# A change to a kernel

A Trainium2 kernel in raw Bass for eight cores. Each change is traced through the code before it is run; then its result is given, and at the end why.

## The inputs

From the reference program:

~~~python
kernel_name = 'mk_sandwich_d1_jaxref_2048_d97cb2'
~~~

The reference program's inputs, by name, type and shape, before any split over the cores:

~~~text
L0_attn_x: float32 [2, 8192, 2048]
L0_attn_q_a_w: float32 [2048, 1536]
L0_attn_q_a_ln_w: float32 [1536]
L0_attn_q_b_w: float32 [1536, 3072]
L0_attn_kv_a_w: float32 [2048, 576]
L0_attn_kv_a_ln_w: float32 [512]
L0_attn_kv_b_w: float32 [512, 4096]
L0_attn_o_w: float32 [2048, 2048]
L0_ffn_SU_ug: float32 [2048]
L0_ffn_SU_dp: float32 [8192]
L0_ffn_Wscale_ug: float32 [16384]
L0_ffn_Wscale_dp: float32 [2048]
L0_ffn_W_up: float32 [8192, 2048]
L0_ffn_W_gate: float32 [8192, 2048]
L0_ffn_W_down: float32 [2048, 8192]
~~~

## The kernel

This version passes the check below. Parts that the changes do not touch are left out, as marked.

~~~python
import contextlib
import math
import numpy as np
import ml_dtypes
import concourse.bass as bass
import concourse.mybir as mybir
from concourse.bass_utils import run_bass_kernel_spmd
F32 = mybir.dt.float32
BF16 = mybir.dt.bfloat16
AF = mybir.ActivationFunctionType
ALU = mybir.AluOpType
AX = mybir.AxisListType
D = 2048
H = 16
QK = 192
VD = 128
# ... lines 17 to 27 left out
T = 8192
OWN = T // 4
NT = OWN // 128
NKT = T // 128
NCH = OWN // 512
# ... lines 33 to 37 left out
def build_program():
    nc = bass.Bass("TRN2", target_bir_lowering=False)
    def din(name, shape, dt):
        return nc.dram_tensor(name, shape, dt, kind="ExternalInput")
    x_own = din("x_own", [OWN, D], F32)
# ... lines 43 to 72 left out
    ospill = nc.dram_tensor("ospill", [H * VD, OWN], BF16)
    x2d = nc.dram_tensor("x2d", [OWN, D], F32)
    zd = nc.dram_tensor("zd", [INTER, OWN], BF16)
    wdp = nc.dram_tensor("wdp", [INTER, D], BF16)
    with contextlib.ExitStack() as ctx:
        def sbuf(name, shape, dt):
            return ctx.enter_context(nc.sbuf_tensor(name, shape, dt))
        def sem(name):
            return ctx.enter_context(nc.semaphore(name))
        AR1 = sbuf("AR1", [128, 24576], F32)
        AR2 = sbuf("AR2", [128, 24576], F32)
        def v32(ar, off, n):
            return ar[:, off:off + n]
        def vbf(ar, off, n):
            return ar.ap().bitcast(BF16)[:, 2 * off:2 * off + n]
        onesb = sbuf("onesb", [128, 128], BF16)
        identb = sbuf("identb", [128, 128], BF16)
# ... lines 90 to 95 stand in the diff
        upsc_cols = sbuf("upsc_cols", [128, 64], F32)
        wscg_cols = sbuf("wscg_cols", [128, 64], F32)
        m64 = sbuf("m64", [128, 128], BF16)
        bns8 = sbuf("bns8", [128, 192], F32)
        mv8 = sbuf("mv8", [128, 16], F32)
        rst8 = sbuf("rst8", [128, 16], F32)
        nmr8 = sbuf("nmr8", [128, 8], F32)
        wqc_sb = sbuf("wqc_sb", [128, 12], F32)
        wkvc_sb = sbuf("wkvc_sb", [128, 4], F32)
        suug_sb = sbuf("suug_sb", [128, 16], F32)
        bnst = sbuf("bnst", [128, 24], F32)
        mvt = sbuf("mvt", [128, 2], F32)
        rstdt = sbuf("rstdt", [128, 4], F32)
        sstat = sbuf("sstat", [128, 16], F32)
        fc = sbuf("fc", [128, 5], F32)
# ... lines 111 to 114 left out
        g1 = ctx.enter_context(nc.psum_tensor("g1", [128, 1024], F32))
        g2 = ctx.enter_context(nc.psum_tensor("g2", [128, 1024], F32))
        g34 = ctx.enter_context(nc.psum_tensor("g34", [128, 1024], F32))
        g5 = ctx.enter_context(nc.psum_tensor("g5", [128, 512], F32))
        g6 = ctx.enter_context(nc.psum_tensor("g6", [128, 512], F32))
        g3 = g34.ap()[:, 0:512]
        g4 = g34.ap()[:, 512:1024]
        psA = g34.ap().bitcast(BF16)[:, 0:1024]
        psB = g34.ap().bitcast(BF16)[:, 1024:2048]
# ... lines 124 to 126 left out
        def stage_end(e, n):
            e.drain().then_inc(s_stage, 1)
            e.wait_ge(s_stage, ENGINES * n)
        def transposes16(e, src, ident, done):
            for j in range(16):
                t = e.transpose((psA if j < 8 else psB)[:, (j % 8) * 128:(j % 8) * 128 + 128],
                                src[:, j * 128:(j + 1) * 128], ident[:, :])
            t.then_inc(done, 1)
        def bn_stats4(e, src, done):
            for j in range(4):
                e.bn_stats(out=bnst[:, j * 6:(j + 1) * 6], in_=src[:, j * 512:(j + 1) * 512])
            e.drain()
            e.bn_aggr(out=mvt[:, 0:2], in_=bnst[:, :]).then_inc(done, 1)
        def ln_rstd(e, done):
            e.activation(out=rstdt[:, 0:1], in_=mvt[:, 1:2], func=AF.Ln, bias=fc[:, 0:1])
            e.drain()
            e.activation(out=rstdt[:, 1:2], in_=rstdt[:, 0:1], func=AF.Exp,
                         scale=-0.5).then_inc(done, 1)
        def evict16(e, dst, done):
            e.copy(out=dst[:, 0:1024], in_=psA[:, :])
            e.drain()
            e.copy(out=dst[:, 1024:2048], in_=psB[:, :]).then_inc(done, 1)
# ... lines 149 to 151 left out
        def const_sp(e):
            for dst, src in ((onesb, ones_bf), (identb, ident_bf), (identf, ident_f32),
                             (h128f, h128), (wqc_sb, wq_cols), (wkvc_sb, wkv_cols),
                             (suug_sb, su_ug_cols), (m64, m64_in), (fc, fconst)):
                e.dma_start(out=dst[:, :], in_=src.ap()).then_inc(s_const, 16)
# ... lines 157 to 159 left out
        def const_dve(e):
            e.wait_ge(s_const, 16 * N_CONST)
            e.memset(onesf[:, :], 1.0)
            e.drain()
            e.tensor_tensor(out=upsc_cols[:, :], in0=upsc_cols[:, :], in1=colscr[:, 0:64],
                            op=ALU.mult)
# ... lines 166 to 171 stand in the diff
            e.drain()
        qaw_bf = vbf(AR1, 0, 16 * 1536)
        qan_own = vbf(AR1, 12288, 12 * OWN)
        qan3 = qan_own.rearrange("p (c t) -> p c t", c=12)
        qatmp = v32(AR2, 4096, 1536)
        ln1tm = vbf(AR2, 5632, 2048)
        ln1fm = vbf(AR2, 6656, 2048)
        sqscr = v32(AR2, 7680, 512)
# ... lines 180 to 188 left out
        def a_sp(e):
            for i in range(NT):
                if i >= 2:
                    e.wait_ge(a_ln, i - 1)
                e.dma_start(out=AR2[:, (i % 2) * 2048:(i % 2) * 2048 + 2048],
                            in_=x_own[i * 128:(i + 1) * 128, :]).then_inc(a_x[i % 2], 16)
        def a_dve(e):
            for i in range(NT):
                xt = AR2[:, (i % 2) * 2048:(i % 2) * 2048 + 2048]
# ... lines 198 to 200 left out
                e.tensor_scalar(out=ln1tm, in0=xt, scalar1=mvt[:, 0:1], scalar2=rstdt[:, 1:2],
                                op0=ALU.subtract, op1=ALU.mult).then_inc(a_ln, 1)
                e.wait_ge(a_tmp, i + 1)
                for k3 in range(3):
# ... lines 205 to 208 left out
                    e.drain()
                e.tensor_tensor(out=sstat[:, 3:4], in0=sstat[:, 0:1], in1=sstat[:, 1:2], op=ALU.add)
                e.drain()
                e.tensor_tensor(out=sstat[:, 4:5], in0=sstat[:, 3:4], in1=sstat[:, 2:3],
                                op=ALU.add).then_inc(a_ssq, 1)
                e.wait_ge(a_qrstd, i + 1)
                e.tensor_scalar(out=ln1tm[:, 0:1536], in0=qatmp, scalar1=rstdt[:, 2:3],
                                scalar2=None, op0=ALU.mult).then_inc(a_qan, 1)
        def a_act(e):
            e.wait_ge(s_const, 16 * N_CONST)
            for i in range(NT):
# ... lines 220 to 226 left out
                e.drain()
                e.copy(out=qatmp[:, 1024:1536], in_=ps4[:, :]).then_inc(a_tmp, 1)
                e.wait_ge(a_ssq, i + 1)
                e.activation(out=rstdt[:, 3:4], in_=sstat[:, 4:5], func=AF.Ln, scale=1.0 / QL,
                             bias=fc[:, 1:2])
                e.drain()
                e.activation(out=rstdt[:, 2:3], in_=rstdt[:, 3:4], func=AF.Exp, scale=-0.5,
                             bias=fc[:, 2:3]).then_inc(a_qrstd, 1)
# ... lines 235 to 237 left out
                e.drain()
                e.copy(out=qan3[:, 8:12, i * 128:(i + 1) * 128],
                       in_=psB[:, 0:512].rearrange("p (c t) -> p c t", c=4)).then_inc(a_qev, 1)
# ... lines 241 to 285 left out
        def b_sync(e):
# ... lines 287 to 304 left out
            e.wait_ge(b_sp, 32 * NCH)
        def b_pe(e):
            def tail(t):
                e.wait_ge(b_rope, t + 1)
                if t > 0:
                    e.wait_ge(b_tev, t)
                for h in range(16):
                    e.transpose(psTn[:, h * 128:(h + 1) * 128],
                                qtm[t % 2][:, h * 192:h * 192 + 128], identb[:, :])
                for p in range(8):
                    m = e.transpose(psTr[:, p * 128:(p + 1) * 128],
                                    qrt[t % 2][:, p * 128:(p + 1) * 128], identb[:, :])
                m.then_inc(b_tp, 1)
            e.wait_ge(b_fold, 1)
            for t in range(NT):
                for half in range(2):
                    if t > 0 or half > 0:
                        e.wait_ge(b_ev, 2 * t + half)
# ... lines 323 to 334 left out
            e.transpose(g5[0:16, 0:128], colscr[:, 64:80], identf[:, :]).then_inc(b_t1, 1)
            e.wait_ge(b_m2, 1)
            e.transpose(g6[0:1, 0:16], colscr[0:16, 80:81], identf[0:16, 0:16]).then_inc(b_t2, 1)
        def b_act(e):
            def tail(t):
                if t % 4 == 0 and t > 0:
                    e.wait_ge(b_sp, 32 * (t // 4))
                e.wait_ge(b_tp, t + 1)
                tau = t % 4
                e.copy(out=qstn.rearrange("p (h t) -> p h t", h=16)[:, :, tau * 128:(tau + 1) * 128],
                       in_=psTn[:, :].rearrange("p (h t) -> p h t", h=16))
                e.copy(out=qstr.rearrange("p (h t) -> p h t", h=8)[:, :, tau * 128:(tau + 1) * 128],
                       in_=psTr[:, 0:1024].rearrange("p (h t) -> p h t", h=8)).then_inc(b_tev, 1)
# ... lines 348 to 365 left out
        def b_dve(e):
# ... lines 367 to 372 left out
            for t in range(NT):
# ... lines 374 to 379 left out
                ct, st = [x.rearrange("p (h d) -> p h d", h=16) for x in cs_sl[t % 2]]
# ... lines 381 to 439 left out
        def dec_at(i, half):
            if i < 5:
                return []
            wd, part = (i - 5) // 4, (i - 5) % 4
# ... lines 444 to 449 left out
        def c_sp(e):
            def load(i):
                if i >= 3:
                    e.wait_ge(c_ln, i - 2)
                e.dma_start(out=xk[i % 3], in_=x_batch[i * 128:(i + 1) * 128, :]
                            ).then_inc(c_x[i % 3], 16)
# ... lines 456 to 467 left out
            for i in range(NKT + 5):
                if i + 2 < NKT:
                    load(i + 2)
                if i >= 6 and (i - 6) % 4 == 1:
                    wd = (i - 6) // 4
# ... lines 473 to 481 left out
            def stats(i):
                e.wait_ge(c_x[i % 3], 16 * (i // 3 + 1))
                for j in range(4):
                    e.bn_stats(out=bnst[:, j * 6:(j + 1) * 6], in_=xk[i % 3][:, j * 512:(j + 1) * 512])
                e.drain()
                e.bn_aggr(out=bns8[:, (i % 2) * 2:(i % 2) * 2 + 2], in_=bnst[:, :]).then_inc(c_bn, 1)
# ... lines 488 to 559 left out
        def c_act(e):
            def rstd(i):
# ... lines 562 to 567 left out
                e.activation(out=bns8[:, 8 + i % 2:9 + i % 2], in_=bns8[:, 10:11], func=AF.Exp,
                             scale=-0.5).then_inc(c_rstd, 1)
            def t_evict(i):
                if i >= 2:
                    e.wait_ge(c_mm, i - 1)
                e.wait_ge(c_tp, i + 1)
                e.copy(out=ln1fmK[i % 2][:, 0:1024], in_=psA[:, :])
                e.copy(out=ln1fmK[i % 2][:, 1024:2048], in_=psB[:, :]).then_inc(c_fm, 1)
            def dec_evict(wd, g):
# ... lines 577 to 586 left out
                else:
                    tau, hg = (g - 16) // 4, (g - 16) % 4
# ... lines 589 to 591 left out
            def lt_evict(i):
                e.wait_ge(c_ktp, i + 1)
                wd, tau = i // 4, i % 4
# ... lines 595 to 606 left out
            for i in range(NKT + 5):
# ... lines 608 to 615 left out
                if i < NKT:
                    e.wait_ge(c_ssq, i + 1)
                    e.activation(out=bns8[:, 11:12], in_=bns8[:, 4 + i % 2:5 + i % 2], func=AF.Ln,
                                 bias=fc[:, 1:2])
# ... lines 620 to 624 left out
                    e.activation(out=kvc_tm[i % 2], in_=psKA[:, :], func=AF.Copy,
                                 scale=bns8[:, 12:13]).then_inc(c_kvc, 1)
# ... lines 627 to 630 left out
        def c_pe(e):
            def tr(i):
                e.wait_ge(c_ln, i + 1)
                if i > 0:
                    e.wait_ge(c_fm, i)
                transposes16(e, ln1tmK[i % 2], identb, c_tp)
            def dec(wd, g):
# ... lines 638 to 643 left out
                for cc in range(4):
# ... lines 645 to 648 left out
                    else:
                        tau, hg = (g - 16) // 4, (g - 16) % 4
# ... lines 651 to 811 left out
        def d_act(e):
            def den(u):
                s = den_slot(u)
                e.wait_ge(d_sc, s + 1)
                e.activation(out=lnd, in_=psS[s % 3][:, 0:512], func=AF.Ln,
                             scale=2.0 ** DEN_LOG2).then_inc(d_exp, 1)
                e.drain()
                if u >= 2:
                    e.wait_ge(d_out, u - 1)
                e.activation(out=rec[u % 2], in_=lnd, func=AF.Exp, scale=-1.0,
                             bias=fc[:, 4:5]).then_inc(d_rec, 1)
            for u, (h, w) in enumerate(UNITS):
                for kg in range(KSTEPS[w]):
# ... lines 825 to 829 left out
                    e.activation(out=exp2[n % NX][:, :, c0:512], in_=psS2[s % 3][:, :, c0:512],
                                 func=AF.Exp, bias=nbias[:, h:h + 1]).then_inc(d_exp, 1)
# ... lines 832 to 834 left out
        def d_dve(e):
# ... lines 836 to 843 left out
            for u, (h, w) in enumerate(UNITS):
                acc, acc2 = dacc[u % 2], dacc2[u % 2]
                for kg in range(KSTEPS[w]):
# ... lines 847 to 849 left out
                    if kg >= 8 * w:
                        r = kg % 2
                        e.tensor_tensor(out=x[:, :, c0:c0 + 128], in0=x[:, :, c0:c0 + 128],
                                        in1=maskT[:, r * 256:(r + 1) * 256].rearrange(
                                            "p (s q) -> p s q", s=2), op=ALU.mult).then_inc(d_msk, 1)
                        e.drain()
                    if kg == 0:
                        e.tensor_copy(out=acc, in_=expS[n % NX]).then_inc(d_acc, 1)
                    else:
                        e.tensor_tensor(out=acc2[:, :, c0:512], in0=acc2[:, :, c0:512],
                                        in1=x[:, :, c0:512], op=ALU.add).then_inc(d_acc, 1)
                    e.drain()
# ... lines 862 to 865 left out
                e.tensor_tensor(out=dsum, in0=acc[:, 0:512], in1=acc[:, 512:1024], op=ALU.add)
                e.drain()
                e.tensor_copy(out=dhi[u % 2], in_=dsum)
                e.drain()
# ... lines 870 to 1081 stand in the diff
        psF = [g5, g6]
        h_w = [sem(f"h_w{s}") for s in range(4)]
        h_wd = [sem("h_wd0"), sem("h_wd1")]
        h_wsc = sem("h_wsc")
        h_gate, h_up, h_silu, h_mid = sem("h_gate"), sem("h_up"), sem("h_silu"), sem("h_mid")
# ... lines 1087 to 1089 left out
        def folds_at(f, w):
            if w > 1 or f == 0:
                return []
            if f == NF - 1:
                return [(f - 1 + w, q) for q in range(4)]
            return [(f - 1, 2 * w), (f - 1, 2 * w + 1)]
        def h_ring_load(e, f):
            for k in range(2):
                if f >= 2:
                    e.wait_ge(h_up, 4 * (f - 1))
                e.dma_start(out=ring[(2 * f + k) % 4][:, :], in_=wug[(2 * f + k) * 128:
# ... lines 1101 to 1106 stand in the diff
            for f in range(NF):
                if f >= 2:
                    h_ring_load(e, f)
                    e.wait_ge(h_f, 4 * (f - 1))
                e.dma_start(out=wdf[f % 2][:, :], in_=wdn[f * 128:(f + 1) * 128, :]
                            ).then_inc(h_wd[f % 2], 16)
        def h_pe(e):
            def had(n):
                e.wait_ge(h_mid, n + 1)
                if n >= 2:
                    e.wait_ge(h_yev, n - 1)
                e.matmul(psY[n % 2][:, :], h128b_sb[:, :], mid[n % 2][:, :], start=True, stop=True
                         ).then_inc(h_y, 1)
# ... lines 1120 to 1150 left out
        def h_act(e):
            def evict(n):
                f, w = n // NCH, n % NCH
                if w == 0 and f > ZRES:
                    e.wait_ge(h_zst[0], 16 * (f - ZRES))
                if w == 2 and f > 0:
                    e.wait_ge(h_zst[1], 16 * f)
                dst = zst[w // 2] if (w >= 2 or f >= ZRES) else zc[f]
# ... lines 1159 to 1161 left out
            for n in range(NF * NCH):
# ... lines 1163 to 1166 left out
                e.activation(out=sg[n % 2][:, :], in_=psG[n % 2], func=AF.Silu,
                             scale=wscg_cols[:, f:f + 1]).then_inc(h_silu, 1)
# ... lines 1169 to 1171 left out
        def h_dve(e):
            def fold_evict(f, q):
# ... lines 1174 to 1176 left out
                e.scalar_tensor_tensor(out=wdo[f % 2][:, q * 512:(q + 1) * 512],
                                       in0=psF[q % 2][:, :], scalar=math.sqrt(0.5),
                                       in1=wsc_bc[:, q * 512:(q + 1) * 512],
                                       op0=ALU.mult, op1=ALU.mult).then_inc(h_fev, 1)
            e.wait_ge(h_wsc, 16)
            for n in range(NF * NCH):
# ... lines 1183 to 1189 left out
                e.scalar_tensor_tensor(out=mid[n % 2][:, :], in0=psU[n % 2],
                                       scalar=upsc_cols[:, f:f + 1], in1=sg[n % 2][:, :],
                                       op0=ALU.mult, op1=ALU.mult).then_inc(h_mid, 1)
        def h_sp(e):
            e.dma_start(out=wsc_bc[:, :], in_=wsc_dp_bc.ap()).then_inc(h_wsc, 16)
            def fold_store(f):
                e.wait_ge(h_fev, 4 * f + 4)
                e.dma_start(out=wdp[f * 128:(f + 1) * 128, :], in_=wdo[f % 2][:, :]
                            ).then_inc(h_wst[f % 2], 16)
            for f in range(NF):
                if f > 0:
                    fold_store(f - 1)
                if f == NF - 1:
                    fold_store(f)
                if f >= ZRES:
                    e.wait_ge(h_yev, NCH * f + 2)
                    e.dma_start(out=zd[f * 128:(f + 1) * 128, 0:1024], in_=zst[0][:, :]
                                ).then_inc(h_zst[0], 16)
# ... lines 1208 to 1217 stand in the diff
        i_w = [sem(f"i_w{s}") for s in range(4)]
        NZ0 = (NF - ZRES) // 4
        i_z = [sem(f"i_z{s}") for s in range(4)]
        i_mm, i_acc, i_ev, i_bs = sem("i_mm"), sem("i_acc"), sem("i_ev"), sem("i_bs")
        i_bn, i_rstd, i_nmr, i_nrm, i_x3 = (sem("i_bn"), sem("i_rstd"), sem("i_nmr"), sem("i_nrm"),
# ... lines 1223 to 1232 left out
        def i_sp(e):
            for k in range(8 * NS):
                g, aq = k // NS, k % NS
                if k == 0:
                    e.wait_ge(h_up, 4 * (NF - 1))
                    e.wait_ge(h_wst[0], 16 * (NF // 2))
                    e.wait_ge(h_wst[1], 16 * (NF // 2))
                elif k == 2:
                    e.wait_ge(h_up, 4 * NF)
                elif k >= 4:
                    wait_slot_used(e, k - 4)
                e.dma_start(out=ring[k % 4].rearrange("p (a o) -> p a o", a=4),
                            in_=wdp.ap().rearrange("(b a) o -> b a o", a=64)[
                                :, aq * 4:(aq + 1) * 4, (g % 4) * 512:(g % 4 + 1) * 512]
                            ).then_inc(i_w[k % 4], 16)
        def i_pool(e):
            e.wait_ge(h_up, 4 * NF)
            e.wait_ge(h_zst[0], 16 * (NF - ZRES))
            for s in range(NZ0):
# ... lines 1252 to 1258 stand in the diff
            e.wait_ge(h_y, NF * NCH)
            e.wait_ge(h_zst[1], 16 * NF)
            e.dma_start(out=xt[0][:, :], in_=x2d[0:128, :]).then_inc(i_x2, 16)
            for s in range(NS):
# ... lines 1263 to 1269 stand in the diff
                                "(a p) t -> p a t", p=128)).then_inc(i_z[q % 4], 16)
            for t in range(8):
                e.wait_ge(i_x3, t + 1)
                e.dma_start(out=out[t * 128:(t + 1) * 128, :], in_=xt[1][:, :]).then_inc(i_out, 16)
                if t < 7:
                    e.dma_start(out=xt[0][:, :], in_=x2d[(t + 1) * 128:(t + 2) * 128, :]
                                ).then_inc(i_x2, 16)
            for t in range(8):
# ... lines 1278 to 1280 left out
                e.dma_start(out=xq[t][:, :], in_=x2d[(8 + t) * 128:(9 + t) * 128, :]
# ... lines 1282 to 1286 left out
            e.wait_ge(i_out, 16 * NT)
        def i_pe(e):
# ... lines 1289 to 1294 left out
            e.wait_ge(h_fev, 4 * NF)
            e.wait_ge(h_yev, 4 * NF)
# ... lines 1297 to 1320 left out
        def i_act(e):
            def tail(j):
                t = j % 8
                e.wait_ge(i_bn, j + 1)
                e.activation(out=rst8[:, t:t + 1], in_=mv8[:, 2 * t + 1:2 * t + 2], func=AF.Ln,
                             bias=fc[:, 0:1])
                e.drain()
                e.activation(out=rst8[:, 8 + t:9 + t], in_=rst8[:, t:t + 1], func=AF.Exp,
                             scale=-0.5).then_inc(i_rstd, 1)
                dst = xt[1] if j < 8 else xt[j % 2]
                e.wait_ge(i_nmr, j + 1)
                if 0 < j < 8:
                    e.wait_ge(i_out, 16 * j)
                elif j == 8:
                    e.wait_ge(i_x3, 8)
                elif j == 9:
                    e.wait_ge(i_out, 16 * 8)
                elif j > 9:
                    e.wait_ge(i_x3, j - 1)
                e.activation(out=dst[:, :], in_=stash[t][:, :], func=AF.Identity,
                             scale=rst8[:, 8 + t:9 + t], bias=nmr8[:, t:t + 1]).then_inc(i_nrm, 1)
            e.wait_ge(h_zst[1], 16 * NF)
# ... lines 1343 to 1352 left out
        def i_dve(e):
            def tail(j):
                t = j % 8
                e.bn_aggr(out=mv8[:, 2 * t:2 * t + 2], in_=bns8[:, t * 24:(t + 1) * 24]
                          ).then_inc(i_bn, 1)
                e.wait_ge(i_rstd, j + 1)
                e.scalar_tensor_tensor(out=nmr8[:, t:t + 1], in0=mv8[:, 2 * t:2 * t + 1], scalar=-1.0,
                                       in1=rst8[:, 8 + t:9 + t], op0=ALU.mult, op1=ALU.mult
                                       ).then_inc(i_nmr, 1)
                if j < 8:
                    e.wait_ge(i_x2, 16 * (j + 1))
                    dst, nrm, res = xt[1], xt[1], xt[0]
                else:
                    e.wait_ge(i_xq[t % 2], 16 * (t // 2 + 1))
                    dst, nrm, res = xq[t], xt[j % 2], xq[t]
                e.wait_ge(i_nrm, j + 1)
                e.tensor_tensor(out=dst[:, :], in0=nrm[:, :], in1=res[:, :], op=ALU.add
                                ).then_inc(i_x3, 1)
            for g in range(8):
# ... lines 1372 to 1375 left out
                if g % 4 == 3:
                    e.drain()
                    for t in range(8):
                        tail((g // 4) * 8 + t)
        with nc.Block() as block:
            @block.tensor
            def _(e):
                a_pe(e)
                stage_end(e, 1)
                b_pe(e)
                stage_end(e, 2)
                c_pe(e)
                stage_end(e, 3)
                d_pe(e)
# ... lines 1390 to 1397 stand in the diff
            def _(e):
                a_act(e)
                stage_end(e, 1)
                b_act(e)
                stage_end(e, 2)
                c_act(e)
                stage_end(e, 3)
                d_act(e)
# ... lines 1406 to 1413 stand in the diff
            def _(e):
                const_dve(e)
                a_dve(e)
                stage_end(e, 1)
                b_dve(e)
                stage_end(e, 2)
                c_dve(e)
                stage_end(e, 3)
                d_dve(e)
# ... lines 1423 to 1430 stand in the diff
            def _(e):
                a_pool(e)
                stage_end(e, 1)
                b_pool(e)
# ... lines 1435 to 1445 stand in the diff
            def _(e):
                const_sp(e)
                a_sp(e)
                stage_end(e, 1)
                b_sync(e)
                stage_end(e, 2)
                c_sp(e)
                stage_end(e, 3)
                d_sp(e)
# ... lines 1455 to 1462 stand in the diff
def _host_inputs(inputs):
    x = np.ascontiguousarray(np.asarray(inputs["L0_attn_x"], dtype=np.float32)
                             .reshape(2 * T, D))
    q_a_w = np.ascontiguousarray(inputs["L0_attn_q_a_w"], dtype=np.float32)
# ... lines 1467 to 1545 left out
~~~

## The check

Each version is built for the chip and then run in the instruction-level simulator with its race detector on. The run must end, and the outputs must be finite and agree with the reference within bounds. A version can fail by a data race, a semaphore race, a deadlock, NaN or inf, wrong values, a read of memory that it has not written, or a refusal by the build. The simulator fills memory that was never written with NaN and refuses most reads of bytes that still belong to an earlier tile.

## Change 1, to the kernel above

~~~diff
--- before.py
+++ after.py
@@ -90,6 +90,7 @@
         identf = sbuf("identf", [128, 128], F32)
         h128f = sbuf("h128f", [128, 128], F32)
         hsu_sb = sbuf("hsu_sb", [128, 16 * 128], BF16)
+        hsun_sb = sbuf("hsun_sb", [128, 12 * 128], BF16)
         h128b_sb = sbuf("h128b_sb", [128, 128], BF16)
         colscr = sbuf("colscr", [128, 256], F32)
         rowscr = sbuf("rowscr", [16, 512], F32)
@@ -166,6 +167,10 @@
             for c in range(16):
                 e.tensor_scalar(out=hsu_sb[:, c * 128:(c + 1) * 128], in0=h128f[:, :],
                                 scalar1=suug_sb[:, c:c + 1], scalar2=1.0 / math.sqrt(2048.0),
+                                op0=ALU.mult, op1=ALU.mult)
+            for c in range(4, 16):
+                e.tensor_scalar(out=hsun_sb[:, (c - 4) * 128:(c - 3) * 128], in0=h128f[:, :],
+                                scalar1=suug_sb[:, c:c + 1], scalar2=-1.0 / math.sqrt(2048.0),
                                 op0=ALU.mult, op1=ALU.mult)
             e.tensor_scalar(out=h128b_sb[:, :], in0=h128f[:, :], scalar1=0.125,
                             scalar2=None, op0=ALU.mult).then_inc(s_folded, 1)
@@ -870,212 +875,222 @@
                 e.tensor_tensor(out=dlo[u % 2], in0=dsum, in1=dhi[u % 2], op=ALU.subtract
                                 ).then_inc(d_hl, 1)
             finish(NU - 1)
-        NW2 = OWN // 256
-        oww = vbf(AR1, 0, 16 * 2048)
-        ohw = [vbf(AR1, 16384 + s * 2048, 16 * 256) for s in range(2)]
-        aofb = [v32(AR2, 12288, 4096), v32(AR2, 16384, 4096)]
-        atm2 = [v32(AR2, 4096, 2048), v32(AR1, 20480, 2048)]
-        lnout = v32(AR2, 6144, 2048)
-        x2t = [v32(AR2, 8192 + s * 2048, 2048) for s in range(2)]
+        oww = vbf(AR2, 5120, 16 * 2048)
+        h_sb = vbf(AR1, 0, 16 * OWN)
+        xres = [v32(AR1, 16384 + s * 2048, 2048) for s in range(2)]
+        aon = v32(AR1, 20480, 2048)
+        oT = [vbf(AR1, 22528 + s * 1024, 2048) for s in range(2)]
+        ln3fm = [vbf(AR2, s * 2048, 16 * 256) for s in range(2)]
+        ln3tm = vbf(AR2, 4096, 2048)
+        fA = [v32(AR2, 21504 + s * 256, 256) for s in range(2)]
+        fB = [v32(AR2, 22016 + s * 256, 256) for s in range(4)]
+        psE = [g1.ap()[:, 0:512], g1.ap()[:, 512:1024], g2.ap()[:, 0:512], g2.ap()[:, 512:1024]]
+        psT = psA
+        psH = [g4, g5.ap(), g6.ap()]
+        st1, mv1, rs1, nm1 = (bns8[:, 0:24], bns8[:, 24:26], bns8[:, 28:29], bns8[:, 30:31])
+        st2, mv2, rs2 = bns8[:, 32:56], bns8[:, 56:58], bns8[:, 60:61]
+        lt1, lt2 = bns8[:, 62:63], bns8[:, 63:64]
         e_ow = sem("e_ow")
         e_oh = [sem("e_oh0"), sem("e_oh1")]
         e_xb = [sem("e_xb0"), sem("e_xb1")]
-        e_mm, e_ev, e_tp, e_at = sem("e_mm"), sem("e_ev"), sem("e_tp"), sem("e_at")
-        e_bn, e_rstd, e_ln, e_x2 = sem("e_bn"), sem("e_rstd"), sem("e_ln"), sem("e_x2")
+        e_mm, e_bn, e_rstd, e_nrm, e_x2 = (sem("e_mm"), sem("e_bn"), sem("e_rstd"), sem("e_nrm"),
+                                           sem("e_x2"))
+        e_bn2, e_rstd2, e_ln, e_tp, e_tev = (sem("e_bn2"), sem("e_rstd2"), sem("e_ln"), sem("e_tp"),
+                                             sem("e_tev"))
+        e_hm, e_hev, e_hb, e_h = sem("e_hm"), sem("e_hev"), sem("e_hb"), sem("e_h")
         e_st = [sem("e_st0"), sem("e_st1")]
-        def psdc(dc):
-            if dc < 8:
-                return (g1, g2)[dc // 4], (dc % 4) * 256
-            return (g3, g4, g5, g6)[(dc - 8) // 2], ((dc - 8) % 2) * 256
-        def e_pool(e):
+        NWH = OWN // 256
+        def h_group(it, dc):
+            if dc not in (1, 2) or it < 3:
+                return None
+            wd, g = (it - 3) // 2, (it - 3) % 2 * 2 + dc - 1
+            return (wd, g) if wd < NWH else None
+        def e_pool_early(e):
             e.dma_start(out=oww.rearrange("p (c n) -> p c n", c=16),
                         in_=o_w.ap().rearrange("(c p) n -> p c n", p=128)).then_inc(e_ow, 16)
+        def e_pool(e):
+            for t in range(NT):
+                if t >= 2:
+                    e.wait_ge(e_mm, 4 * (t - 1))
+                e.dma_start(out=oT[t % 2].rearrange("p (hh t) -> p hh t", hh=16),
+                            in_=ospill[:, :].rearrange("(hh p) t -> p hh t", p=128)[
+                                :, :, t * 128:(t + 1) * 128]).then_inc(e_oh[t % 2], 16)
         def e_sp(e):
-            def load_heads(w):
-                if w >= 2:
-                    e.wait_ge(e_mm, w - 1)
-                e.dma_start(out=ohw[w % 2].rearrange("p (hh t) -> p hh t", hh=16),
-                            in_=ospill[:, :].rearrange("(hh p) t -> p hh t", p=128)[
-                                :, :, w * 256:(w + 1) * 256]).then_inc(e_oh[w % 2], 16)
-            def residual(w):
-                for tau in range(2):
-                    i = w * 2 + tau
-                    if i >= 1:
-                        e.wait_ge(e_x2, i)
-                    e.dma_start(out=AR2[:, (w % 2) * 2048:(w % 2) * 2048 + 2048],
-                                in_=x_own[i * 128:(i + 1) * 128, :]).then_inc(e_xb[w % 2], 16)
-                    e.wait_ge(e_x2, i + 1)
-                    e.dma_start(out=x2d[i * 128:(i + 1) * 128, :], in_=x2t[w % 2][:, :]
-                                ).then_inc(e_st[w % 2], 16)
-            load_heads(0)
-            for w in range(NW2):
-                if w + 1 < NW2:
-                    load_heads(w + 1)
-                if w > 0:
-                    residual(w - 1)
-            residual(NW2 - 1)
-            e.wait_ge(e_st[0], 16 * NW2)
-            e.wait_ge(e_st[1], 16 * NW2)
+            def load(t):
+                if t >= 2:
+                    e.wait_ge(e_st[t % 2], 16 * (t // 2))
+                    e.wait_ge(e_ln, t - 1)
+                e.dma_start(out=xres[t % 2], in_=x_own[t * 128:(t + 1) * 128, :]
+                            ).then_inc(e_xb[t % 2], 16)
+            load(0)
+            load(1)
+            for t in range(NT):
+                e.wait_ge(e_x2, t + 1)
+                e.dma_start(out=x2d[t * 128:(t + 1) * 128, :], in_=xres[t % 2]
+                            ).then_inc(e_st[t % 2], 16)
+                if t + 2 < NT:
+                    load(t + 2)
+            e.wait_ge(e_st[0], 16 * (NT // 2))
+            e.wait_ge(e_st[1], 16 * (NT // 2))
         def e_pe(e):
-            def tail(w):
-                for tau in range(2):
-                    i = 2 * w + tau
-                    if tau == 0:
-                        e.wait_ge(e_ev, min(w + 2, NW2))
-                    if i > 0:
-                        e.wait_ge(e_at, i)
-                    for dc in range(16):
-                        t = e.transpose((g1 if dc < 8 else g2)[:, (dc % 8) * 128:(dc % 8) * 128 + 128],
-                                        aofb[w % 2][:, dc * 256 + tau * 128:dc * 256 + (tau + 1) * 128],
-                                        identf[:, :])
-                    t.then_inc(e_tp, 1)
+            def tr(t, half):
+                e.wait_ge(e_ln, t + 1)
+                if 2 * t + half > 0:
+                    e.wait_ge(e_tev, 2 * t + half)
+                for j in range(8):
+                    m = e.transpose(psT[:, j * 128:(j + 1) * 128],
+                                    ln3tm[:, (half * 8 + j) * 128:(half * 8 + j + 1) * 128],
+                                    identb[:, :])
+                m.then_inc(e_tp, 1)
+            def had(wd, g):
+                if g == 0:
+                    e.wait_ge(e_tev, 4 * (wd + 1))
+                for i in range(4):
+                    n = (wd * 4 + g) * 4 + i
+                    if n >= 3 and (n - 3) % 2 == 1:
+                        e.wait_ge(e_hev, (n - 3) // 2 + 1)
+                    elif n >= 3:
+                        e.wait_ge(e_hb, (n - 3) // 2 + 1)
+                    for k in range(4):
+                        c = 4 * k + i
+                        minus = bin(g & k).count("1") % 2
+                        lhs = hsun_sb[:, (c - 4) * 128:(c - 3) * 128] if minus else \
+                            hsu_sb[:, c * 128:(c + 1) * 128]
+                        m = e.matmul(psH[n % 3][:, 0:256], lhs,
+                                     ln3fm[wd % 2][:, c * 256:(c + 1) * 256],
+                                     start=(k == 0), stop=(k == 3))
+                    m.then_inc(e_hm, 1)
             e.wait_ge(e_ow, 16)
-            for w in range(NW2):
-                if w > 0:
-                    e.wait_ge(e_ev, w)
-                if w > 1:
-                    e.wait_ge(e_at, 2 * (w - 1))
-                if w > 0:
-                    for _ in range(16):
-                        e.matmul(g1[:, 0:512], onesb[:, :], hsu_sb[:, 0:512], start=True, stop=True)
-                e.wait_ge(e_oh[w % 2], 16 * (w // 2 + 1))
-                for dc in range(16):
-                    pst, col = psdc(dc)
-                    for hh in range(16):
-                        m = e.matmul(pst[:, col:col + 256],
-                                     oww[:, hh * 2048 + dc * 128:hh * 2048 + (dc + 1) * 128],
-                                     ohw[w % 2][:, hh * 256:(hh + 1) * 256],
-                                     start=(hh == 0), stop=(hh == 15))
-                m.then_inc(e_mm, 1)
-                if w > 0:
-                    tail(w - 1)
-            tail(NW2 - 1)
+            for it in range(NT + 3):
+                for dc in range(4):
+                    if it < NT:
+                        if dc == 0:
+                            e.wait_ge(e_oh[it % 2], 16 * (it // 2 + 1))
+                        if it > 0:
+                            e.wait_ge(e_nrm, 4 * (it - 1) + dc + 1)
+                        for hh in range(16):
+                            m = e.matmul(psE[dc], oT[it % 2][:, hh * 128:(hh + 1) * 128],
+                                         oww[:, hh * 2048 + dc * 512:hh * 2048 + (dc + 1) * 512],
+                                         start=(hh == 0), stop=(hh == 15))
+                        m.then_inc(e_mm, 1)
+                    if dc == 0 and 2 <= it < NT + 2:
+                        tr(it - 2, 1)
+                    if h_group(it, dc):
+                        had(*h_group(it, dc))
+                    if dc == 3 and 1 <= it < NT + 1:
+                        tr(it - 1, 0)
         def e_act(e):
-            def tail(w):
-                for tau in range(2):
-                    i = 2 * w + tau
-                    e.wait_ge(e_tp, i + 1)
-                    if i >= 2:
-                        e.wait_ge(e_ln, i - 1)
-                    e.copy(out=atm2[tau][:, 0:1024], in_=g1[:, :])
+            def t_evict(t, half):
+                wd = t // 2
+                if t % 2 == 0 and half == 0 and wd >= 2:
+                    e.wait_ge(e_hm, 16 * (wd - 1))
+                e.wait_ge(e_tp, 2 * t + half + 1)
+                e.copy(out=ln3fm[wd % 2].rearrange("p (c t) -> p c t", c=16)[
+                           :, half * 8:(half + 1) * 8, (t % 2) * 128:(t % 2) * 128 + 128],
+                       in_=psT[:, :].rearrange("p (c t) -> p c t", c=8)).then_inc(e_tev, 1)
+            def h_evict(wd, g):
+                for p in range(2):
+                    j = (wd * 4 + g) * 2 + p
+                    if j >= 2:
+                        e.wait_ge(e_hb, j - 1)
+                    e.wait_ge(e_hm, 2 * j + 2)
+                    e.copy(out=fA[j % 2], in_=psH[(2 * j + 1) % 3][:, 0:256]).then_inc(e_hev, 1)
+            for it in range(NT + 3):
+                if 2 <= it < NT + 2:
+                    t_evict(it - 2, 1)
+                if h_group(it, 1):
+                    h_evict(*h_group(it, 1))
+                if 1 <= it < NT + 1:
+                    t = it - 1
+                    e.wait_ge(e_bn2, t + 1)
+                    e.activation(out=lt2, in_=mv2[:, 1:2], func=AF.Ln, bias=fc[:, 0:1])
                     e.drain()
-                    e.copy(out=atm2[tau][:, 1024:2048], in_=g2[:, :]).then_inc(e_at, 1)
-                    e.wait_ge(e_bn, i + 1)
-                    ln_rstd(e, e_rstd)
-            for w in range(NW2):
-                e.wait_ge(e_mm, w + 1)
-                a = aofb[w % 2]
-                e.copy(out=a[:, 0:1024], in_=g1[:, :])
-                e.copy(out=a[:, 1024:2048], in_=g2[:, :])
-                e.copy(out=a[:, 2048:2560], in_=g3[:, :])
-                e.copy(out=a[:, 2560:3072], in_=g4[:, :])
-                e.copy(out=a[:, 3072:3584], in_=g5[:, :])
+                    e.activation(out=rs2, in_=lt2, func=AF.Exp, scale=-0.5).then_inc(e_rstd2, 1)
+                if h_group(it, 2):
+                    h_evict(*h_group(it, 2))
+                if it < NT:
+                    e.wait_ge(e_bn, it + 1)
+                    e.activation(out=lt1, in_=mv1[:, 1:2], func=AF.Ln, bias=fc[:, 0:1])
+                    e.drain()
+                    e.activation(out=rs1, in_=lt1, func=AF.Exp, scale=-0.5).then_inc(e_rstd, 1)
+                    e.drain()
+                    if it > 0:
+                        e.wait_ge(e_x2, it)
+                    for dc in range(4):
+                        e.activation(out=aon[:, dc * 512:(dc + 1) * 512], in_=psE[dc], func=AF.Copy,
+                                     scale=rs1).then_inc(e_nrm, 1)
+                if 1 <= it < NT + 1:
+                    t_evict(it - 1, 0)
+        def e_dve(e):
+            def stats(t, dc):
+                e.wait_ge(e_mm, 4 * t + dc + 1)
+                e.bn_stats(out=st1[:, dc * 6:(dc + 1) * 6], in_=psE[dc])
+            def butterfly(wd, g):
+                for p in range(2):
+                    j = (wd * 4 + g) * 2 + p
+                    even = psH[(2 * j) % 3][:, 0:256]
+                    e.wait_ge(e_hev, j + 1)
+                    e.tensor_tensor(out=fB[2 * p], in0=even, in1=fA[j % 2], op=ALU.add)
+                    e.tensor_tensor(out=fB[2 * p + 1], in0=even, in1=fA[j % 2], op=ALU.subtract
+                                    ).then_inc(e_hb, 1)
                 e.drain()
-                e.copy(out=a[:, 3584:4096], in_=g6[:, :]).then_inc(e_ev, 1)
-                if w > 0:
-                    tail(w - 1)
-            tail(NW2 - 1)
-        def e_dve(e):
-            for i in range(NT):
-                w, tau = i // 2, i % 2
-                e.wait_ge(e_at, i + 1)
-                bn_stats4(e, atm2[tau], e_bn)
-                e.wait_ge(e_rstd, i + 1)
-                e.tensor_scalar(out=lnout[:, :], in0=atm2[tau][:, :], scalar1=mvt[:, 0:1],
-                                scalar2=rstdt[:, 1:2], op0=ALU.subtract, op1=ALU.mult
-                                ).then_inc(e_ln, 1)
+                for p in range(2):
+                    for s, op in ((0, ALU.add), (2, ALU.subtract)):
+                        c = 4 * g + p + s
+                        m = e.tensor_tensor(out=h_sb[:, c * OWN + wd * 256:c * OWN + (wd + 1) * 256],
+                                            in0=fB[p], in1=fB[p + 2], op=op)
+                m.then_inc(e_h, 1)
                 e.drain()
-                e.wait_ge(e_xb[w % 2], 16 * (2 * (w // 2) + tau + 1))
-                n = 2 * (w // 2) + tau
-                if n > 0:
-                    e.wait_ge(e_st[w % 2], 16 * n)
-                e.tensor_tensor(out=x2t[w % 2][:, :], in0=lnout[:, :],
-                                in1=AR2[:, (w % 2) * 2048:(w % 2) * 2048 + 2048],
-                                op=ALU.add).then_inc(e_x2, 1)
-        h_sb = vbf(AR2, 0, 16 * OWN)
-        fA = [v32(AR1, c * 512, 512) for c in range(16)]
-        fB = [v32(AR1, 8192 + c * 512, 512) for c in range(16)]
-        ln3fm = vbf(AR1, 16384, 16 * 512)
-        ln3v = ln3fm.rearrange("p (c t) -> p c t", c=16)
-        ln3tm = vbf(AR1, 20480, 2048)
-        xb3 = v32(AR1, 21504, 2048)
-        g_x, g_bn, g_rstd, g_ln = sem("g_x"), sem("g_bn"), sem("g_rstd"), sem("g_ln")
-        g_tp, g_fm, g_mm, g_ev, g_h = sem("g_tp"), sem("g_fm"), sem("g_mm"), sem("g_ev"), sem("g_h")
-        def g_sp(e):
-            for i in range(NT):
-                if i >= 1:
-                    e.wait_ge(g_ln, i)
-                e.dma_start(out=xb3[:, :], in_=x2d[i * 128:(i + 1) * 128, :]).then_inc(g_x, 16)
-        def g_dve(e):
-            for w in range(NCH):
-                for tau in range(4):
-                    i = w * 4 + tau
-                    e.wait_ge(g_x, 16 * (i + 1))
-                    bn_stats4(e, xb3, g_bn)
-                    e.wait_ge(g_rstd, i + 1)
-                    e.tensor_scalar(out=ln3tm[:, :], in0=xb3[:, :], scalar1=mvt[:, 0:1],
-                                    scalar2=rstdt[:, 1:2], op0=ALU.subtract, op1=ALU.mult
-                                    ).then_inc(g_ln, 1)
-                e.wait_ge(g_ev, 16 * (w + 1))
-                cur, nxt = fA, fB
-                for st in range(4):
-                    step = 1 << st
-                    for c in range(16):
-                        dst = nxt[c][:, :] if st < 3 else h_sb[:, c * OWN + w * 512:
-                                                               c * OWN + w * 512 + 512]
-                        t = e.tensor_tensor(out=dst, in0=cur[c & ~step][:, :], in1=cur[c | step][:, :],
-                                            op=ALU.subtract if c & step else ALU.add)
-                    if st == 3:
-                        t.then_inc(g_h, 1)
+            for it in range(NT + 3):
+                if it < NT:
+                    stats(it, 0)
+                if 1 <= it < NT + 1:
+                    t = it - 1
+                    e.wait_ge(e_rstd, t + 1)
+                    e.scalar_tensor_tensor(out=nm1, in0=mv1[:, 0:1], scalar=-1.0, in1=rs1,
+                                           op0=ALU.mult, op1=ALU.mult)
                     e.drain()
-                    cur, nxt = nxt, cur
-        def g_act(e):
-            for w in range(NCH):
-                for tau in range(4):
-                    i = w * 4 + tau
-                    e.wait_ge(g_bn, i + 1)
-                    ln_rstd(e, g_rstd)
-                    e.wait_ge(g_tp, i + 1)
-                    if w > 0:
-                        e.wait_ge(g_mm, 16 * w)
-                    e.copy(out=ln3v[:, 0:8, tau * 128:(tau + 1) * 128],
-                           in_=psA[:, :].rearrange("p (c t) -> p c t", c=8))
+                    e.wait_ge(e_nrm, 4 * t + 4)
+                    e.wait_ge(e_xb[t % 2], 16 * (t // 2 + 1))
+                    e.scalar_tensor_tensor(out=xres[t % 2], in0=aon, scalar=nm1, in1=xres[t % 2],
+                                           op0=ALU.add, op1=ALU.add).then_inc(e_x2, 1)
                     e.drain()
-                    e.copy(out=ln3v[:, 8:16, tau * 128:(tau + 1) * 128],
-                           in_=psB[:, :].rearrange("p (c t) -> p c t", c=8)).then_inc(g_fm, 1)
-                if w > 0:
-                    e.wait_ge(g_h, w)
-                for c in range(16):
-                    e.wait_ge(g_mm, 16 * w + c + 1)
-                    e.copy(out=fA[c][:, :], in_=(g5, g6)[c % 2][:, :]).then_inc(g_ev, 1)
-        def g_pe(e):
-            for w in range(NCH):
-                for tau in range(4):
-                    i = w * 4 + tau
-                    e.wait_ge(g_ln, i + 1)
-                    if i > 0:
-                        e.wait_ge(g_fm, i)
-                    transposes16(e, ln3tm, identb, g_tp)
-                e.wait_ge(g_fm, 4 * (w + 1))
-                for c in range(16):
-                    n = 16 * w + c
-                    if n >= 2:
-                        e.wait_ge(g_ev, n - 1)
-                    e.matmul((g5, g6)[c % 2][:, :], hsu_sb[:, c * 128:(c + 1) * 128],
-                             ln3fm[:, c * 512:(c + 1) * 512], start=True, stop=True
-                             ).then_inc(g_mm, 1)
+                    for j in range(4):
+                        e.bn_stats(out=st2[:, j * 6:(j + 1) * 6],
+                                   in_=xres[t % 2][:, j * 512:(j + 1) * 512])
+                    e.drain()
+                    e.bn_aggr(out=mv2, in_=st2).then_inc(e_bn2, 1)
+                if it < NT:
+                    stats(it, 1)
+                if 1 <= it < NT + 1:
+                    t = it - 1
+                    e.wait_ge(e_rstd2, t + 1)
+                    if t > 0:
+                        e.wait_ge(e_tp, 2 * t)
+                    e.tensor_scalar(out=ln3tm, in0=xres[t % 2], scalar1=mv2[:, 0:1], scalar2=rs2,
+                                    op0=ALU.subtract, op1=ALU.mult).then_inc(e_ln, 1)
+                if h_group(it, 1):
+                    butterfly(*h_group(it, 1))
+                if it < NT:
+                    stats(it, 2)
+                if h_group(it, 2):
+                    butterfly(*h_group(it, 2))
+                if it < NT:
+                    stats(it, 3)
+                    e.drain()
+                    e.bn_aggr(out=mv1, in_=st1).then_inc(e_bn, 1)
         NF = INTER // 128
         ZRES = 36
-        P0 = [vbf(AR1, a * 512, 1024) for a in range(ZRES)]
-        P1 = [vbf(AR2, a * 512, 1024) for a in range(NF - ZRES)]
+        P0 = [vbf(AR2, a * 512, 1024) for a in range(ZRES)]
+        P1 = [vbf(AR1, a * 512, 1024) for a in range(NF - ZRES)]
         zc = P0 + P1
-        wdf = [vbf(AR1, 18432 + s * 1024, 2048) for s in range(2)]
-        wdo = [vbf(AR1, 20480 + s * 1024, 2048) for s in range(2)]
-        wsc_bc = v32(AR1, 22528, 2048)
-        ring = [vbf(AR2, 16384 + s * 1024, 2048) for s in range(4)]
-        sg = [v32(AR2, 20480 + s * 512, 512) for s in range(2)]
-        mid = [vbf(AR2, 21504 + s * 256, 512) for s in range(2)]
-        zst = [vbf(AR2, 22016 + s * 512, 1024) for s in range(2)]
+        wdf = [vbf(AR2, 18432 + s * 1024, 2048) for s in range(2)]
+        wdo = [vbf(AR2, 20480 + s * 1024, 2048) for s in range(2)]
+        wsc_bc = v32(AR2, 22528, 2048)
+        ring = [vbf(AR1, 16384 + s * 1024, 2048) for s in range(4)]
+        sg = [v32(AR1, 20480 + s * 512, 512) for s in range(2)]
+        mid = [vbf(AR1, 21504 + s * 256, 512) for s in range(2)]
+        zst = [vbf(AR1, 22016 + s * 512, 1024) for s in range(2)]
         psU = [g1.ap()[:, 0:512], g2.ap()[:, 0:512]]
         psG = [g1.ap()[:, 512:1024], g2.ap()[:, 512:1024]]
         psY = [g3, g4]
@@ -1101,6 +1116,9 @@
                                                                    (2 * f + k + 1) * 128, :]
                             ).then_inc(h_w[(2 * f + k) % 4], 16)
         def h_pool_early(e):
+            e.wait_ge(e_ln, NT)
+            e.wait_ge(e_st[0], 16 * (NT // 2))
+            e.wait_ge(e_st[1], 16 * (NT // 2))
             h_ring_load(e, 0)
             h_ring_load(e, 1)
         def h_pool(e):
@@ -1208,10 +1226,10 @@
                 e.wait_ge(h_yev, NCH * f + 4)
                 e.dma_start(out=zd[f * 128:(f + 1) * 128, 1024:2048], in_=zst[1][:, :]
                             ).then_inc(h_zst[1], 16)
-        stash = ([vbf(AR1, 18432 + t * 1024, 2048) for t in range(6)]
-                 + [vbf(AR2, 14336 + t * 1024, 2048) for t in range(2)])
-        xt = [v32(AR2, 20480 + s * 2048, 2048) for s in range(2)]
-        xq = [v32(AR1, t * 2048, 2048) for t in range(8)]
+        stash = ([vbf(AR2, 18432 + t * 1024, 2048) for t in range(6)]
+                 + [vbf(AR1, 14336 + t * 1024, 2048) for t in range(2)])
+        xt = [v32(AR1, 20480 + s * 2048, 2048) for s in range(2)]
+        xq = [v32(AR2, t * 2048, 2048) for t in range(8)]
         psD = [g1.ap()[:, 0:512], g1.ap()[:, 512:1024], g2.ap()[:, 0:512], g2.ap()[:, 512:1024],
                g3, g4, g5.ap(), g6.ap()]
         NS = 16
@@ -1252,7 +1270,7 @@
                 a = ZRES + 4 * s
                 if s >= 4:
                     e.wait_ge(i_z[s % 4], 16 * (s // 4))
-                e.dma_start(out=AR2.ap().bitcast(BF16)[:, s * 4096:(s + 1) * 4096].rearrange(
+                e.dma_start(out=AR1.ap().bitcast(BF16)[:, s * 4096:(s + 1) * 4096].rearrange(
                                 "p (a t) -> p a t", t=1024),
                             in_=zd[a * 128:(a + 4) * 128, 0:1024].rearrange("(a p) t -> p a t", p=128)
                             ).then_inc(i_z[s % 4], 16)
@@ -1263,7 +1281,7 @@
                 q = NZ0 + s
                 wait_slot_used(e, 3 * NS + s)
                 e.wait_ge(i_z[q % 4], 16 * (q // 4))
-                ar, col = (AR1, s * 4 * 1024) if s * 4 < ZRES else (AR2, (s * 4 - ZRES) * 1024)
+                ar, col = (AR2, s * 4 * 1024) if s * 4 < ZRES else (AR1, (s * 4 - ZRES) * 1024)
                 e.dma_start(out=ar.ap().bitcast(BF16)[:, col:col + 4096].rearrange(
                                 "p (a t) -> p a t", t=1024),
                             in_=zd[s * 512:(s + 1) * 512, 1024:2048].rearrange(
@@ -1390,8 +1408,6 @@
                 stage_end(e, 4)
                 e_pe(e)
                 stage_end(e, 5)
-                g_pe(e)
-                stage_end(e, 6)
                 h_pe(e)
                 i_pe(e)
             @block.scalar
@@ -1406,8 +1422,6 @@
                 stage_end(e, 4)
                 e_act(e)
                 stage_end(e, 5)
-                g_act(e)
-                stage_end(e, 6)
                 h_act(e)
                 i_act(e)
             @block.vector
@@ -1423,8 +1437,6 @@
                 stage_end(e, 4)
                 e_dve(e)
                 stage_end(e, 5)
-                g_dve(e)
-                stage_end(e, 6)
                 h_dve(e)
                 i_dve(e)
             @block.gpsimd
@@ -1435,11 +1447,11 @@
                 stage_end(e, 2)
                 c_pool(e)
                 stage_end(e, 3)
+                e_pool_early(e)
                 stage_end(e, 4)
                 e_pool(e)
+                h_pool_early(e)
                 stage_end(e, 5)
-                h_pool_early(e)
-                stage_end(e, 6)
                 h_pool(e)
                 i_pool(e)
             @block.sync
@@ -1455,8 +1467,6 @@
                 stage_end(e, 4)
                 e_sp(e)
                 stage_end(e, 5)
-                g_sp(e)
-                stage_end(e, 6)
                 h_sp(e)
                 i_sp(e)
     return nc
~~~

### Trace

1. The hunks in order.
   - `hsun_sb` [128, 12*128] BF16 is added, and `const_dve` fills it.
   - Stages e and g are replaced by one fused stage e. Its buffers are `oww` and `ln3fm`, `ln3tm`, `fA`, `fB` in AR2, and `h_sb`, `xres`, `aon`, `oT` in AR1. Its PSUM views are `psE` (g1, g2), `psT` (g3's bank) and `psH` (g4, g5, g6). It has new `e_*` semaphores.
   - The AR1 and AR2 views of stages h and i swap.
   - `h_pool_early` gains three waits.
   - `stash`, `xt`, `xq` and two DMA targets in `i_pool` swap.
   - The Block loses stage 6, and `e_pool_early` moves before `stage_end(e, 4)`.

2. Space. The arenas take 2*98304 = 196608 bytes. The printed small buffers add: 256+256 (onesb, identb), 512+512 (identf, h128f), 4096 (hsu), 256 (h128b), 1024, 2048, 3*256, 768, 64+64+32, 48+16+64, 96+8+16+64+20. Those come to 10988. With `hsun_sb` at 3072 the total is 210668 against about 212,800 usable (the Trainium skill's page on SBUF gives about 208 KiB). Lines 111-114 are left out, so the total is not final; the printed part fits.

3. Is `hsun_sb` indexed out of range? It is read at `(c - 4) * 128` only when `bin(g & k).count("1") % 2` is 1. With k = 0 that is 0, so c >= 4 and blocks 0..11 are used. `const_dve` writes exactly c = 4..15, with scale -1/sqrt(2048). Closed by the range.

4. Do the values match the removed 16-way butterfly? `had` sums c = 4k+i over k with sign by g & k, which handles the upper two index bits. `butterfly` makes fB[0], fB[1] from i = 0, 1 and fB[2], fB[3] from i = 2, 3. It then writes c = 4g+p and 4g+p+2. That is the lower two bits of the same transform, so the values match.

5. Do buffers of the new stage e overlap?
   - AR2: ln3fm 0..4096, ln3tm 4096..5120, oww 5120..21504, fA to 22016, fB to 23040.
   - AR1: h_sb 0..16384, xres to 20480, aon to 22528, oT to 24576.
   
   They are disjoint. `e_pool_early` writes oww while stage d may run; the AR2 use of d is left out, so nothing is concluded there.

6. Token path, t = 0.
   - `stats(0, dc)` waits `e_mm` at 1..4, then `bn_aggr` raises `e_bn` to 1.
   - ACT writes `rs1`, drains, and scales psE into `aon`, with `e_nrm` reaching 4.
   - DVE at it = 1 waits `e_rstd` 1, `e_nrm` 4 and `e_xb[0]` 16, writes `xres[0]` and raises `e_x2`.
   
   PE rewrites psE[0] only after `e_nrm` 1, and ACT rewrites `aon` for t = 1 only after `e_x2` 1. This much closes.

7. `xres` reuse. `load(2)` waits `e_st[0]` 16 and `e_ln` 1, so both the store and the last DVE read of tile 0 are over. `h_pool_early` writes ring at AR1 16384..20480, which is xres, after `e_ln` NT and both `e_st` totals of 16*8. Closed by those three waits.

8. psH reuse, three banks. For n >= 3, `had` waits until the reader of n-3 has finished: `e_hev` when n-3 is odd, `e_hb` when it is even. At n = 3 it runs `e.wait_ge(e_hb, (n - 3) // 2 + 1)`, which is `e_hb` >= 1. No bank is overwritten early. Question: can `e_hb` reach 1 while PE stands there? That needs the order on DVE and ACT.

9. First trip with a group: it = 3, where `h_group(3, 1)` gives (0, 0).
   - PE finishes psE[0], `tr(1, 1)` and psE[1], then enters `had(0, 0)`. `e_tev` >= 4 is met once ACT runs `t_evict(1, 1)` at the head of its it = 3.
   - n = 0, 1, 2 go into g4, g5, g6 and raise `e_hm` to 3. At n = 3 PE waits for `e_hb` >= 1.

10. ACT at it = 3. After `t_evict(1, 1)` comes `h_evict(0, 0)`.
    - p = 0, j = 0: `e_hm` >= 2 is met, the copy runs, and `e_hev` becomes 1.
    - p = 1, j = 1: `e.wait_ge(e_hm, 2 * j + 2)` asks for 4. `e_hm` is 3, so ACT waits for matmul n = 3.
    - Only after `h_evict` does the code reach `e.wait_ge(e_bn2, t + 1)` and the Exp with `.then_inc(e_rstd2, 1)` for t = 2. `e_rstd2` therefore stands at 2, from it = 1 and it = 2.

11. DVE at it = 3. `stats(3, 0)` runs, then x2 and bn2 for t = 2 go through (ACT did `e_rstd` and `e_nrm` for t = 2 at it = 2), and `stats(3, 1)` has its `e_mm`. Next is `e.wait_ge(e_rstd2, t + 1)`, which asks for 3. `butterfly(0, 0)`, the first source of `e_hb`, stands after that wait.

12. Can any other increment break this? `e_hb` is raised only in `butterfly`, `e_rstd2` only in `e_act`, and `e_hm` only in `had`. Each engine runs these waits in program order. So PE waits for DVE (`e_hb` 1), DVE waits for ACT (`e_rstd2` 3), and ACT waits for PE (`e_hm` 4). The counts stand at 0, 2 and 3 for good. The cycle is closed and does not depend on timing.

13. Remaining places, briefly. P0 and wdf in AR2 fill 0..20480, wdo and wsc_bc end at 24576. In AR1, P1 ends at 14336 and ring, sg, mid, zst lie in 16384..23040. The swap keeps them disjoint. Removing stage 6 is uniform on the five engine programs. Left-out lines of h and i cannot affect stage e.

14. Weighing. The overlap of oww with stage d cannot be judged from the printed lines. The three-engine cycle in stage e at it = 3 is certain on every schedule, and stage e is printed whole. The forecast is that the run stops with PE, ACT and DVE waiting on one another.

Verdict before the run: it deadlocks (chance of passing: 3 in 100).

### Result

The version deadlocked.

~~~text
DeadlockException: Deadlock detected!
simulate(): machine quiescent with 5 timeline(s) still parked — deadlock:
  Core 0: DVE waits for ACT, ACT waits for PE, PE waits for DVE.
  Core 0: DVE is stuck at I-55944 (EventSemaphore, just before kernel.py:1070): e_rstd2 (Sem187) is 2 and must be >= 3. ACT I-45742 (Activation, kernel.py:1008) would add 1, but comes 5 instructions after I-45737, where ACT is stuck; 13 more instructions would add to it.
  Core 0: ACT is stuck at I-45737 (EventSemaphore, just before kernel.py:997): e_hm (Sem191) is 3 and must be >= 4. PE I-21405 (Matmult, kernel.py:959) would add 1, but comes 4 instructions after I-21401, where PE is stuck; 124 more instructions would add to it.
  Core 0: PE is stuck at I-21401 (EventSemaphore, just before kernel.py:959): e_hb (Sem193) is 0 and must be >= 1. DVE I-55949 (TensorTensor, kernel.py:1034) would add 1, but comes 5 instructions after I-55944, where DVE is stuck; 63 more instructions would add to it.
  Core 0: SP is stuck at I-59589 (EventSemaphore, just before kernel.py:923): e_ln (Sem188) is 2 and must be >= 3. DVE I-55946 (TensorScalarPtr, kernel.py:1070) would add 1, but comes 2 instructions after I-55944, where DVE is stuck; 13 more instructions would add to it.
  Core 0: PL is stuck at I-58513 (EventSemaphore, just before kernel.py:915): e_mm (Sem181) is 14 and must be >= 16. PE I-21422 (Matmult, kernel.py:972) would add 1, but comes 21 instructions after I-21401, where PE is stuck; 49 more instructions would add to it.
~~~

## Trying a fix

Steps 9 to 12 found this: DVE stands at e_rstd2 2 of 3, ACT at e_hm 3 of 4, PE at e_hb 0 of 1. The repair must issue ACT's Exp raising `e_rstd2` before `h_evict(*h_group(it, 1))`; its `e_bn2` count depends on no matmul of `had`.

~~~diff
--- before.py
+++ after.py
@@ -999,6 +999,4 @@
                 if 2 <= it < NT + 2:
                     t_evict(it - 2, 1)
-                if h_group(it, 1):
-                    h_evict(*h_group(it, 1))
                 if 1 <= it < NT + 1:
                     t = it - 1
@@ -1007,4 +1005,6 @@
                     e.drain()
                     e.activation(out=rs2, in_=lt2, func=AF.Exp, scale=-0.5).then_inc(e_rstd2, 1)
+                if h_group(it, 1):
+                    h_evict(*h_group(it, 1))
                 if h_group(it, 2):
                     h_evict(*h_group(it, 2))
~~~

At it = 3, `e_bn2` reaches 3 after `stats(3, 0)`, so ACT raises `e_rstd2` to 3 before it can park on `e_hm`. DVE enters `butterfly(0, 0)`, raises `e_hb` to 1, and PE issues n = 3. Later groups follow the same order. No buffer, count or space total changes. The remaining risk is a fault the deadlock hid. Chance of passing: 88 in 100.

The patched version passed the check.

The run confirms that the patch cures the cycle and exposes no second fault; the patched version was not run on a chip. It keeps the whole change and gives up only that ACT's first `h_evict` of a trip could precede the `e_bn2` wait. The try's "depends on no matmul of `had`" holds only within the same trip: from `it` = 4, `e_bn2` follows earlier butterflies. It is not the only order that would do: by the printed lines, moving DVE's `butterfly(*h_group(it, 1))` ahead of its `e_rstd2` wait would also break this cycle, but that version was not run.

## Why change 1 failed

The rule comes from the code: each engine passes its waits in program order, so no engine may wait, ahead of its part in freeing a PSUM bank, for a count that another engine issues only after an eviction that itself needs that bank freed. Before the change, stage g freed g5 and g6 by ACT copies alone, into 16 `fA` buffers, after the window's `g_rstd` counts. A chip would hang too: the Trainium skill's page on debugging hangs lists an unsatisfiable set of waits as a usual cause.

The trace in hindsight. The forecast before the first run was right. Steps 9 to 11 decided it, and step 12 closed the cycle. `e_mm` at 14 agrees with three full trips and two of four `psE` groups at `it` = 3.

Step 5 left open whether `oww`, loaded by `e_pool_early` before `stage_end(e, 4)`, meets stage d, since stage d's views are left out. The failing run got past stage d, and the patched version keeps that load and passes the check, which settles it for the simulator. Step 2 left the space total open; the build accepted it.

To carry over. When per-engine work is software-pipelined and a group of matmuls needs its own consumers to free PSUM banks before it finishes, write out the first trip with a group for all three engines. Check that no engine, before its part in freeing a bank, waits for something that another engine issues only after work that needs that bank freed.
